# A change to a kernel

A Trainium2 kernel in raw Bass. Each change is traced through the code before it is run; then its result is given, and at the end why.

## The inputs

From the reference program:

~~~python
kernel_name = 'mk_audio_tower_d1_tok_audfeat1024_r4_a05583'
~~~

The reference program's inputs, by name, type and shape:

~~~text
x: float32 [64, 125, 128]
L0_tok_W: float32 [256, 256]
L0_tok_b: float32 [256]
L0_tok_gamma: float32 [256]
L0_tok_beta: float32 [256]
L0_attn_Wq: float32 [256, 256]
L0_attn_Wk: float32 [256, 256]
L0_attn_Wv: float32 [256, 256]
L0_attn_Wo: float32 [256, 256]
L0_ffn_router_w: float32 [256, 4]
L0_ffn_router_b: float32 [4]
L0_ffn_w1: float32 [4, 256, 1024]
L0_ffn_w3: float32 [4, 256, 1024]
L0_ffn_w2: float32 [4, 1024, 256]
~~~

## The kernel

This version passes the check below. Parts that the changes do not touch are left out, as marked.

~~~python
from contextlib import ExitStack
import concourse.bass as bass
from concourse import mybir
F32 = mybir.dt.float32
F32R = mybir.dt.float32r
I32 = mybir.dt.int32
U32 = mybir.dt.uint32
ALU = mybir.AluOpType
ACT = mybir.ActivationFunctionType
AX = mybir.AxisListType
CLIPS, SEQ, HEADS, HD = 64, 64, 16, 16
DM = HEADS * HD
TOKENS = CLIPS * SEQ
TILE = 128
PAIRS = TOKENS // (2 * TILE)
EXPERTS, FF = 4, 1024
KC = DM // 128
R = 32
VW = HD + 1
BLOCK = 512
REGION = TOKENS + BLOCK
BLOCKS = (2 * TOKENS + EXPERTS * (BLOCK - 1)) // BLOCK
ROW = 264
# ... lines 24 to 59 left out
def wait(eng, sem, value):
    if not isinstance(value, int) or value > 0:
        eng.wait_ge(sem, value)
def wait_apart(eng, passed, sem, value):
    wait(eng, sem, value)
    eng.sem_inc(passed, 1)
# ... lines 66 to 76 left out
class Shared:
    def __init__(self, nc, ctx):
        def sb(name, shape, dt=F32):
            return ctx.enter_context(nc.sbuf_tensor(name, shape, dt))
# ... lines 81 to 85 left out
        self.scat_hi = ctx.enter_context(nc.semaphore("scat_hi"))
        self.scat_lo = ctx.enter_context(nc.semaphore("scat_lo"))
# ... lines 88 to 100 left out
def attention_phase(nc, patches, w_tok, vecs, w_qkv, w_o, w_r, consts, w13, w2, out, rows, shared):
    with ExitStack() as ctx:
        def sb(name, shape, dt=F32):
            return ctx.enter_context(nc.sbuf_tensor(name, shape, dt))
        def sem(name):
            return ctx.enter_context(nc.semaphore(name))
        K = sb("K", [128, NCONST])
        wtok = sb("wtok", [128, KC, DM])
# ... lines 109 to 117 left out
        def k(name):
            return K[:, C[name][0]:C[name][1]]
        pt = sb("pt", [128, 2, KC, 128])
# ... lines 121 to 123 left out
        mv1 = sb("mv1", [128, 2, 2])
        sd1 = sb("sd1", [128, 2])
        rs1 = sb("rs1", [128, 2])
        st2 = sb("st2", [128, 2, 6])
        mv2 = sb("mv2", [128, 2, 2])
        sd2 = sb("sd2", [128, 2])
        rs2 = sb("rs2", [128, 2])
        h = [sb(f"h{s}", [128, 2, DM]) for s in range(2)]
        held = [sb(f"held{s}", [128, 2, DM]) for s in range(2)]
        hn = sb("hn", [128, 2, DM])
        hnTh = sb("hnTh", [128, 2, KC, 128], F32R)
        hnTl = sb("hnTl", [128, 2, KC, 128], F32R)
# ... lines 136 to 141 left out
        tk = sb("tk", [128, 2, 8, 128])
# ... lines 143 to 151 left out
        prob = sb("prob", [128, 2, 1024])
        rden = sb("rden", [128, 2, 2, 4, 2])
        an = sb("an", [128, 2, 2, 8, HD])
        ath = sb("ath", [128, 2, 2, 2, 64], F32R)
        atl = sb("atl", [128, 2, 2, 2, 64], F32R)
        x2 = sb("x2", [128, 2, DM])
        st3 = sb("st3", [128, 2, 6])
        mv3 = sb("mv3", [128, 2, 2])
        sd3 = sb("sd3", [128, 2])
        rs3 = sb("rs3", [128, 2])
        xrow = [sb(f"xrow{s}", [128, 2, ROW]) for s in range(2)]
# ... lines 163 to 189 left out
        ihi = sb("ihi", [128, 2, 1], U32)
        ilo = sb("ilo", [128, 2, 1], U32)
# ... lines 192 to 205 left out
        PS = ctx.enter_context(nc.psum_tensor("PS", [128, 8, 512], F32))
        M0, M1, M2, M3, P0, D0, D1, P1 = (PS[:, n, :] for n in range(8))
        DB, PB = (D0, D1), (P0, P1)
        def at_bank(u):
            return P1[:, u * 256:(u + 1) * 256].rearrange("p (c g q) -> p c g q", c=2, g=2)
# ... lines 211 to 218 left out
        S = {n: sem(n) for n in names}
# ... lines 220 to 222 left out
        def _(sp):
# ... lines 224 to 230 left out
            def write_padding():
# ... lines 232 to 237 left out
                                     pad[:, 0:tiles, :]).then_inc(S["pad_out"], 16)
                sp.dma_start(rows[EXPERTS * REGION:EXPERTS * REGION + BLOCK, :].rearrange("(s p) n -> p s n", p=128),
                             pad[:, :, :]).then_inc(S["pad_out"], 16)
            def step(i, par, embed, front, att, back, route):
                if isinstance(i, int) and i == PAIRS:
                    write_padding()
                if embed and not (isinstance(i, int) and i < -1):
                    wait(sp, S["e_done"], i + 2)
                    sp.dma_start(pt[:, :, :, :], patches[i + 2]).then_inc(S["pt_in"], 16)
                if att:
                    wait(sp, S["h_ready"], i + 1)
                    wait(sp, S["x2_ready"], i - 1)
                    sp.dma_start(held[par][:, :, :], h[par][:, :, :]).then_inc(S[f"held_in{par}"], 16)
                if back:
                    wait(sp, S["x2_ready"], i)
                    sp.dma_start(out[bass.ds((i - 1) * 256, 256), :].rearrange("(u p) n -> p u n", p=128),
                                 x2[:, :, :]).then_inc(S["out_stored"], 16)
# ... lines 255 to 259 left out
            sp.wait_ge(S["out_stored"], 16 * PAIRS)
        @block.tensor
        def _(pe):
            pe.wait_ge(S["embed_in"], 16 * 3)
            def distances(a, u):
                if u == 1:
                    wait(pe, S["dist_ready"], 4 * a + 2)
                for j in range(8):
                    mm = pe.matmul(DB[j // 4][:, (j % 4) * 128:(j % 4 + 1) * 128], tk[:, u, j, :],
                                   tq[:, u, j, :, :].rearrange("p g q -> p (g q)"), start=True, stop=True)
                mm.then_inc(S["d_done"], 1)
            def densities(a, u, g):
                if u == 1:
                    wait(pe, S["den_ready"], 4 * a + 2)
                wait(pe, S["ybd_ready"], 4 * a + 4 - 2 * g)
                own = slice(g * 8, g * 8 + 8)
# ... lines 276 to 281 stand in the diff
                wait(pe, S["sq_ready"], 2 * f + u + 1)
                wait(pe, S["v_ready"], 4 * f + 2 * u + 2)
                for m in range(8):
                    mm = pe.transpose(PS[:, 2 * u + m // 4, (m % 4) * 128:(m % 4 + 1) * 128],
                                      aug[:, u, 1, 2 * m:2 * m + 2, :, :].rearrange("p a b c -> p (a b c)"),
                                      k("ident"))
                mm.then_inc(S["tk_done"], 1)
                if att:
                    wait(pe, S["dist_ready"], 4 * a + 3 + u)
                for m in range(8):
                    mm = pe.matmul(DB[u][:, m * 64:(m + 1) * 64],
                                   aug[:, u, 0, 2 * m:2 * m + 2, :, :].rearrange("p a b c -> p (a b c)"),
                                   k("fold"), start=True, stop=True)
                mm.then_inc(S["tq_done"], 1)
            def project(f, u):
                for bank, n0, n1, done in ((2 * u, 0, 2 * DM, "qk_done"), (2 * u + 1, 2 * DM, 3 * DM, "v_done")):
                    for t, (x, w) in enumerate(((hnTh, wqkvh), (hnTh, wqkvl), (hnTl, wqkvh))):
                        if t == 2 and u == 0 and bank == 0:
                            wait(pe, S["hnTl_ready"], f + 1)
                        for c in range(KC):
                            mm = pe.matmul(PS[:, bank, 0:n1 - n0], x[:, u, c, :], w[:, c, n0:n1],
                                           start=(t == 0 and c == 0), stop=(t == 2 and c == KC - 1))
# ... lines 304 to 327 stand in the diff
                    wait(pe, S["xs_ready"], i + 1 if att else PAIRS)
                    wait(pe, S["yl_ready"], i + 1 if att else PAIRS)
# ... lines 330 to 366 stand in the diff
                                              an[:, u, c, :, :].rearrange("p a b -> p (a b)"), k("ident"))
                    mm.then_inc(S["at_done"], 1)
                if att:
                    distances(a, 1)
                    densities(a, 1, 0)
                if back:
                    wait(pe, S["at_ready"], 2 * i)
                    wait(pe, S["atl_ready"], 2 * i)
                    for u in range(2):
                        for t, (x, w) in enumerate(((ath, woh), (ath, wol), (atl, woh))):
                            for g in range(2):
                                mm = pe.matmul(M2[:, u * DM:(u + 1) * DM], x[:, u, g, :, :].rearrange("p c q -> p (c q)"),
                                               w[:, g, :], start=(t == 0 and g == 0), stop=(t == 2 and g == 1))
                    mm.then_inc(S["wo_done"], 1)
                if att:
                    densities(a, 1, 1)
                if front:
                    transpose_factors(f, a, 0, att)
# ... lines 385 to 390 stand in the diff
                        wait(pe, S["den_ready"], 4 * a + 4)
                    for u in range(2):
                        for c in range(KC):
                            mm = pe.transpose(P1[:, (2 * u + c) * 128:(2 * u + c + 1) * 128],
                                              xrow[1 - par][:, u, c * 128:(c + 1) * 128], k("ident"))
                    mm.then_inc(S["xnt_done"], 1)
                    wait(pe, S["xnT_ready"], i)
                    for u in range(2):
                        for c in range(KC):
                            mm = pe.matmul(P1[:, u * 4:u * 4 + 4], xnT[:, u, c, :], wr[:, c, :],
                                           start=(c == 0), stop=(c == KC - 1))
# ... lines 402 to 407 stand in the diff
                                     k("ident"))
                    for u in range(2):
                        mm = pe.matmul(P0[:, 256:320], yb[:, u, :, :, :, :].rearrange("p s a b c -> p (s a b c)"),
                                       k("fold"), start=(u == 0), stop=(u == 1))
                    mm.then_inc(S["xy_done"], 1)
                if back:
# ... lines 414 to 416 left out
                    pe.matmul(P1[:, 16:24], k("tri"), msk, start=True, stop=True)
                    pe.matmul(P1[:, 24:32], k("ones"), msk, start=True, stop=True).then_inc(S["px_done"], 1)
            walk(pe, step)
        @block.vector
        def _(dve):
# ... lines 422 to 439 left out
            def stats(src, st, mv, p, n1, n2, ready, upto):
                dve.wait_ge(ready, upto)
                for u in range(2):
                    last = dve.bn_stats(st[:, u, :], src(u)).then_inc(S[n1], 1)
                wait_apart(dve, S["passed_dve"], S[n1], 2 * p + 2)
                for u in range(2):
                    last = dve.bn_aggr(mv[:, u, :], st[:, u, :]).then_inc(S[n2], 1)
            def inverse(sd, rs, p, n1, n2):
                dve.wait_ge(S[n1], p + 1)
                dve.reciprocal(rs[:, :], sd[:, :]).then_inc(S[n2], 1)
                dve.wait_ge(S[n2], p + 1)
            def densities(a, u):
                for n, half in enumerate((u == 0, u == 1)):
                    half = int(half)
                    dve.wait_ge(S["p_done"], 4 * a + 2 * u + n + 1)
                    if n == 0:
                        wait(dve, S["w_ready"], 2 * a - 1 + u)
                    dve.tensor_scalar(den[:, u, half * 512:(half + 1) * 512], PB[half][:, :], 1e-6, None,
                                      ALU.max).then_inc(S["den_ready"], 1)
            def add_density(a, u):
                dve.wait_ge(S["dist_ready"], 4 * a + 2 * u + 2)
                dve.wait_ge(S["den_ready"], 4 * a + 2 * u + 2)
                dve.tensor_tensor(dsum[:, u, :], dist[:, u, :], den[:, u, :], ALU.add).then_inc(S["dsum_ready"], 1)
            def probabilities(a, u):
                dve.wait_ge(S["e_ready"], 2 * a + u + 1)
                if u == 0:
                    wait(dve, S["av_done"], 2 * a)
                dve.tensor_tensor(prob[:, u, :], dist[:, u, :], den[:, u, :], ALU.mult).then_inc(S["w_ready"], 1)
            def normalise(b, u):
                dve.wait_ge(S["av_done"], 2 * b + u + 1)
                for g in range(2):
                    own = slice(64 * g, 64 * g + 64)
                    den_ps = PS[own, 1 + 2 * u:3 + 2 * u, 0:16 * VW].rearrange(
                        "p k (j c d e) -> p k j c d e", j=4, c=2, d=2)[:, :, :, :, g, HD]
                    dve.reciprocal(rden[own, u, :, :, :], den_ps).then_inc(S["rden_ready"], 1)
                if u == 0:
                    wait(dve, S["at_done"], b)
                for g in range(2):
                    own = slice(64 * g, 64 * g + 64)
                    dve.wait_ge(S["rden_ready"], 4 * b + 2 * u + g + 1)
                    for q in range(2):
                        o_ps = PS[own, 1 + 2 * u + q, 0:16 * VW].rearrange(
                            "p (j c d e) -> p j c d e", j=4, c=2, d=2)[:, :, :, g, 0:HD]
                        dst = an[own, u, :, 4 * q:4 * q + 4, :].rearrange("p c j e -> p j c e")
                        dve.tensor_tensor(dst, o_ps, rden[own, u, q, :, :].unsqueeze(3).to_broadcast([64, 4, 2, HD]),
                                          ALU.mult).then_inc(S["an_ready"], 1)
            def project_out(f, u, par):
                dve.wait_ge(S["v_done"], 2 * f + u + 1)
                for c in range(2):
                    own = slice(64 * c, 64 * c + 64)
                    dve.tensor_copy(v[1 - par][own, u, :, c, :, 0:HD],
                                    PS[own, 2 * u + 1, 0:DM].rearrange("p (j g e) -> p j g e", j=8, g=2))\
                       .then_inc(S["v_ready"], 1)
                dve.wait_ge(S["sq_ready"], 2 * f + u + 1)
                if u == 0:
                    wait(dve, S["xy_done"], f)
                dve.tensor_reduce(nrm[:, u, :, :].rearrange("p a b -> p (a b)"),
                                  sq[:, u, :].rearrange("p (a e) -> p a e", e=HD), AX.X, ALU.add)\
                   .then_inc(S["nrm_ready"], 1)
                dve.wait_ge(S["nrm_ready"], 2 * f + u + 1)
                dve.tensor_scalar(nrm[:, u, 0, :], nrm[:, u, 0, :], 0.25, None, ALU.mult).then_inc(S["nq_ready"], 1)
                dve.wait_ge(S["nq_ready"], 2 * f + u + 1)
                nq = nrm[:, u, 0, :].unsqueeze(2).to_broadcast([128, HEADS, 2])
                nk = nrm[:, u, 1, :].unsqueeze(2).to_broadcast([128, HEADS, 2])
                clip = k("clip").unsqueeze(1).to_broadcast([128, HEADS, 2])
                neg = k("negclip").unsqueeze(1).to_broadcast([128, HEADS, 2])
                dve.tensor_tensor(aug[:, u, 0, :, :, HD], nq, clip, ALU.mult).then_inc(S["aug_ready"], 1)
                dve.tensor_tensor(aug[:, u, 1, :, :, HD + 1], nk, clip, ALU.mult).then_inc(S["aug_ready"], 1)
                for copy in range(2):
                    dve.scalar_tensor_tensor(out=xb[:, u, copy, u, :, :].rearrange("p c h -> p h c"), in0=nk,
                                             scalar=1.0, in1=neg, op0=ALU.subtract, op1=ALU.mult)\
                       .then_inc(S["aug_ready"], 1)
                    dve.scalar_tensor_tensor(out=yb[:, u, copy, u, :, :].rearrange("p c h -> p h c"), in0=nq,
                                             scalar=1.0, in1=neg, op0=ALU.subtract, op1=ALU.mult)\
                       .then_inc(S["aug_ready"], 1)
            def gates(c, par):
                g0 = 5 * c
                dve.wait_ge(S["ex_ready"], c + 1)
                dve.tensor_tensor(mg[:, :, :], ex[:, :, :], mask[par][:, :, :], ALU.mult).then_inc(S["gate_step"], 1)
                dve.wait_ge(S["gate_step"], g0 + 1)
                dve.tensor_reduce(s2[:, :], mg[:, :, :], AX.X, ALU.add).then_inc(S["gate_step"], 1)
                dve.wait_ge(S["gate_step"], g0 + 2)
                dve.reciprocal(r2[:, :], s2[:, :]).then_inc(S["gate_step"], 1)
                dve.wait_ge(S["gate_step"], g0 + 3)
                dve.tensor_tensor(xrow[par][:, :, DM:DM + 4], mg[:, :, :],
                                  r2[:, :].unsqueeze(2).to_broadcast([128, 2, 4]), ALU.mult).then_inc(S["gate_step"], 1)
                dve.tensor_copy(xrow[par][:, :, DM + 4:DM + 5], tokno[:, :].unsqueeze(2)).then_inc(S["gate_step"], 1)
                dve.wait_ge(S["gate_step"], g0 + 5)
                dve.tensor_scalar(tokno[:, :], tokno[:, :], 256.0, None, ALU.add).then_inc(S["tok_step"], 1)
# ... lines 529 to 538 stand in the diff
                    dve.wait_ge(S["const_in"], 16 * 4)
                    dve.tensor_scalar(wqkv[:, :, 0:DM], wqkv[:, :, 0:DM], -2.0, None, ALU.mult).then_inc(S["init_ready"], 1)
                    dve.wait_ge(S["init_ready"], 6)
                    dve.tensor_copy(wqkvh[:, :, :], wqkv[:, :, :]).then_inc(S["init_ready"], 1)
                    dve.tensor_copy(woh[:, :, :], wo[:, :, :]).then_inc(S["init_ready"], 1)
                    dve.wait_ge(S["init_ready"], 8)
                    dve.tensor_tensor(wqkvl[:, :, :], wqkv[:, :, :], wqkvh[:, :, :].bitcast(F32), ALU.subtract)\
                       .then_inc(S["init_ready"], 1)
# ... lines 547 to 598 stand in the diff
                                      rbias[:, :].unsqueeze(1).to_broadcast([128, 2, 4]), ALU.add).then_inc(S["lg_ready"], 1)
                    dve.wait_ge(S["lg_ready"], i)
                    g0 = 4 * b
# ... lines 602 to 609 left out
                    dve.tensor_tensor(gt[:, :, :, :].rearrange("p u i j -> p u (i j)"),
                                      gt[:, :, :, :].rearrange("p u i j -> p u (i j)"),
                                      k("after").unsqueeze(1).to_broadcast([128, 2, 16]), ALU.mult).then_inc(S["gt_ready"], 1)
                    dve.tensor_tensor(ge[:, :, :, :].rearrange("p u i j -> p u (i j)"),
                                      ge[:, :, :, :].rearrange("p u i j -> p u (i j)"),
                                      k("before").unsqueeze(1).to_broadcast([128, 2, 16]), ALU.mult).then_inc(S["ge_ready"], 1)
                    dve.wait_ge(S["gt_ready"], 4 * b + 3)
                    dve.wait_ge(S["ge_ready"], 4 * b + 3)
                    dve.tensor_tensor(gt[:, :, :, :], gt[:, :, :, :], ge[:, :, :, :], ALU.add).then_inc(S["gt_ready"], 1)
                    dve.wait_ge(S["rk_ready"], 2 * b + 1)
                    wait(dve, S["ex_ready"], b)
                    dve.tensor_tensor(lm[:, :, :], lg[:, :, :], m1[:, :, :].to_broadcast([128, 2, 4]), ALU.subtract)\
                       .then_inc(S["lm_ready"], 1)
                    dve.wait_ge(S["gt_ready"], 4 * b + 4)
                    dve.tensor_reduce(rk[:, :, :].rearrange("p u e -> p (u e)"),
                                      gt[:, :, :, :].rearrange("p u i j -> p (u i) j"), AX.X, ALU.add)\
                       .then_inc(S["rk_ready"], 1)
                    dve.wait_ge(S["rk_ready"], 2 * b + 2)
                    wait(dve, S["slot_ready"], 2 * (i - 2))
                    dve.tensor_scalar(mask[1 - par][:, :, :], rk[:, :, :], 1.5, None, ALU.is_lt).then_inc(S["mask_ready"], 1)
# ... lines 630 to 648 stand in the diff
                       .then_inc(S["tkb_ready"], 1)
                    dve.wait_ge(S["xy_done"], f + 1)
                    if att:
                        dve.wait_ge(S["p_done"], 4 * a + 4)
                    xT = P0[:, 0:256].rearrange("p (u n) -> p u n", u=2)
                    yT = P0[:, 256:320]
# ... lines 655 to 657 left out
                    dve.wait_ge(S["xs_hi"], f + 1)
                    dve.tensor_tensor(xs[64:128, :, :], xT[64:128], xs[64:128, :, :].bitcast(F32), ALU.subtract)\
                       .then_inc(S["xs_ready"], 1)
# ... lines 661 to 666 stand in the diff
            def link(ins):
                n[0] += 1
                ins.then_inc(S["tab_step"], 1)
                dve.wait_ge(S["tab_step"], n[0])
            dve.wait_ge(S["slot_step"], 14 * (PAIRS - 1) + 4)
            link(dve.tensor_tensor(cnt[:, :], base[:, :], k("region"), ALU.subtract))
            link(dve.tensor_tensor(cmpb[:, :, :], cnt[:, :].unsqueeze(2).to_broadcast([128, 4, 9]),
                                   k("steps").unsqueeze(1).to_broadcast([128, 4, 9]), ALU.is_gt))
            link(dve.tensor_reduce(nb[:, :], cmpb[:, :, :], AX.X, ALU.add))
            link(dve.tensor_copy(cum[:, 0:1], nb[:, 0:1]))
            for e in range(1, 4):
                link(dve.tensor_tensor(cum[:, e:e + 1], cum[:, e - 1:e], nb[:, e:e + 1], ALU.add))
# ... lines 679 to 700 left out
        def _(act):
            act.wait_ge(S["embed_in"], 16 * 3)
            act.wait_ge(S["zero_ready"], 5)
            def deviation(mv, sd, p, eps, n1, n2, used):
                act.wait_ge(S[n1], 2 * p + 2)
                wait(act, S[used], p)
                act.activation(sd[:, :], mv[:, :, 1], ACT.Sqrt, bias=k(eps)).then_inc(S[n2], 1)
            def distances(a, u):
                act.wait_ge(S["d_done"], 2 * a + u + 1)
                for half in range(2):
                    if half == 0:
                        wait(act, S["w_ready"], 2 * a - 1 + u)
                    act.activation(dist[:, u, half * 512:(half + 1) * 512], DB[half][:, :], ACT.Relu)\
                       .then_inc(S["dist_ready"], 1)
# ... lines 715 to 718 left out
            def split(f, u):
                act.wait_ge(S["qk_done"], 2 * f + u + 1)
                wait(act, S["nrm_ready"], 2 * f + u - 1 if u else 2 * f)
                act.activation(sq[:, u, :], PS[:, 2 * u, :], ACT.Square).then_inc(S["sq_ready"], 1)
# ... lines 723 to 729 left out
            def weights(a, u):
                act.wait_ge(S["c_ready"], 2 * a + u + 1)
                act.activation(dist[:, u, :], dist[:, u, :], ACT.Ln).then_inc(S["ln_ready"], 1)
                act.wait_ge(S["ln_ready"], 2 * a + u + 1)
                act.activation(dist[:, u, :], dist[:, u, :], ACT.Exp, scale=-2.0).then_inc(S["e_ready"], 1)
            def factors(f, a, u, att):
                act.wait_ge(S["tk_done"], 2 * f + u + 1)
                if att and u == 0:
                    act.wait_ge(S["d_done"], 2 * a + 2)
                act.activation(tk[:, u, 0:4, :].rearrange("p a b -> p (a b)"), PS[:, 2 * u, :], ACT.Copy)\
                   .then_inc(S["tka_ready"], 1)
                act.wait_ge(S["tq_done"], 2 * f + u + 1)
                for g in range(2):
                    own = slice(64 * g, 64 * g + 64)
                    act.activation(tq[own, u, :, g, :], DB[u][own, :].rearrange("p (m q) -> p m q", m=8),
                                   ACT.Copy).then_inc(S["tq_ready"], 1)
# ... lines 746 to 759 stand in the diff
                if back:
                    act.wait_ge(S["at_done"], i)
                    wait(act, S["wo_done"], b)
                    for u in range(2):
                        act.activation(ath[:, u, :, :, :].rearrange("p g c q -> p c g q"), at_bank(u), ACT.Copy)\
                           .then_inc(S["at_ready"], 1)
                if att:
                    distances(a, 1)
                if back:
                    deviation(mv3, sd3, b, "eps_ln", "mv3_ready", "sd3_ready", "rs3_ready")
                if front:
                    split(f, 1)
                if back:
                    act.wait_ge(S["xnt_done"], i)
                    wait(act, S["lg_done"], b)
                    act.activation(xnT[:, :, :, :].rearrange("p a b c -> p (a b c)"), P1[:, :], ACT.Copy)\
                       .then_inc(S["xnT_ready"], 1)
# ... lines 777 to 790 stand in the diff
                    wait(act, S["gate_step"], 5 * b)
                    act.activation(ex[:, :, :], lm[:, :, :], ACT.Exp).then_inc(S["ex_ready"], 1)
                    act.wait_ge(S["px_done"], i)
# ... lines 794 to 799 stand in the diff
            pool.wait_ge(S["embed_in"], 16 * 3)
            pool.memset(pad[:, :, :], 0.0).then_inc(S["padzero_ready"], 1)
            for s in range(2):
                pool.memset(xrow[s][:, :, DM + 4:ROW], 0.0).then_inc(S["padzero_ready"], 1)
            pool.wait_ge(S["padzero_ready"], 3)
            pool.tensor_copy(pad[:, :, DM + 4:DM + 5], k("dump").unsqueeze(2)).then_inc(S["pad_ready"], 1)
            def add_roots(a, u):
                pool.wait_ge(S["ra_ready"], 2 * a + u + 1)
                pool.wait_ge(S["rb_ready"], 2 * a + u + 1)
                pool.tensor_tensor(dist[:, u, :], dist[:, u, :], dsum[:, u, :], ALU.add).then_inc(S["c_ready"], 1)
            def step(i, par, embed, front, att, back, route):
                g, f, a, b = i + 2, i + 1, i, i - 1
                if route:
                    c = i - 2
                    s0 = 14 * c
                    pool.wait_ge(S["px_ready"], c + 1)
# ... lines 816 to 827 left out
                    link(6, pool.tensor_tensor(t2[:, :, 0:1], mask[par][:, :, 0:1], mask[par][:, :, 1:2], ALU.add))
                    link(7, pool.tensor_tensor(t2[:, :, 1:2], t2[:, :, 0:1], mask[par][:, :, 2:3], ALU.add))
                    link(8, pool.tensor_tensor(t3[:, :, 0:1], slot[:, :, 1:2], mask[par][:, :, 0:1], ALU.mult))
                    link(9, pool.tensor_tensor(t3[:, :, 1:3], slot[:, :, 2:4], t2[:, :, :], ALU.mult))
                    link(10, pool.tensor_tensor(hi[:, :, :], t3[:, :, 0:1], t3[:, :, 1:2], ALU.add))
                    link(11, pool.tensor_tensor(hi[:, :, :], hi[:, :, :], t3[:, :, 2:3], ALU.add))
                    link(12, pool.tensor_tensor(t2[:, :, :], slot[:, :, 0:2], slot[:, :, 2:4], ALU.add))
                    link(13, pool.tensor_tensor(tot[:, :, :], t2[:, :, 0:1], t2[:, :, 1:2], ALU.add))
                    link(14, pool.tensor_tensor(lo[:, :, :], tot[:, :, :], hi[:, :, :], ALU.subtract))
                    wait(pool, S["scat_hi"], 32 * c)
                    wait_apart(pool, S["passed_pool"], S["scat_lo"], 32 * c)
                    pool.tensor_copy(ihi[:, :, :], hi[:, :, :]).then_inc(S["slot_ready"], 1)
                    pool.tensor_copy(ilo[:, :, :], lo[:, :, :]).then_inc(S["slot_ready"], 1)
# ... lines 841 to 846 stand in the diff
                        .then_inc(S["yg_ready"], 1)
                    pool.wait_ge(S["yg_ready"], g + 1)
                    wait(pool, S["hn_ready"], 2 * (g - 1))
                    if att:
# ... lines 851 to 866 stand in the diff
                        head = K[:, C["head"][0] + g * 8:C["head"][0] + g * 8 + 8].unsqueeze(2).to_broadcast([128, 8, 64])
                        for part, dst, ready in ((yh, ybdh, "yh_ready"), (yl, ybdl, "yl_ready")):
                            pool.wait_ge(S[ready], f + 1)
                            if att:
                                pool.wait_ge(S["p_done"], 4 * a + 4)
                            pool.tensor_tensor(dst[:, own, :], part[:, :].bitcast(F32).unsqueeze(1).to_broadcast([128, 8, 64]),
                                               head, ALU.mult).then_inc(S["ybd_ready"], 1)
            walk(pool, step)
def mixture_phase(nc, rows, w13, w2, consts, out, shared):
    with ExitStack() as ctx:
        def sb(name, shape, dt=F32):
            return ctx.enter_context(nc.sbuf_tensor(name, shape, dt))
        def sem(name):
            return ctx.enter_context(nc.semaphore(name))
        ident = sb("identb", [128, 128])
# ... lines 882 to 898 left out
        PS = ctx.enter_context(nc.psum_tensor("PB", [128, 8, 512], F32))
        names = """ident_in gsel_ready gsum_ready gate_ready tok_ready t_done xh_ready xl_ready wah_ready wal_ready wbh_ready
            wbl_ready h1_done h3_done act1_ready hid_ready hh_ready hl_ready o_done oy_act oy_dve added passed_pool""".split()
        S = {n: sem(n) for n in names}
# ... lines 903 to 960 left out
        def _(pe):
            pe.wait_ge(S["ident_in"], 16)
            def transpose_x(i):
# ... lines 964 to 966 left out
                for c in range(KC):
                    for r in range(4):
                        mm = pe.transpose(PS[:, T + c, r * 128:(r + 1) * 128], xg[:, r, c * 128:(c + 1) * 128],
                                          ident[:, :])
                mm.then_inc(S["t_done"], 1)
            def hidden(i, par, c):
# ... lines 973 to 977 left out
                for w, (bank, used, done) in enumerate(((H1, "act1_ready", "h1_done"), (H3, "hid_ready", "h3_done"))):
                    wait(pe, S[used], n - 1)
                    for m in range(KC):
                        for t, (a, b) in enumerate(((wah, xh[par]), (wah, xl[par]), (wal, xh[par]))):
                            mm = pe.matmul(PS[:, bank + c % 2, :], a[:, c, w, m, :], b[:, m, :],
                                           start=(m == 0 and t == 0), stop=(m == KC - 1 and t == 2))
                    mm.then_inc(S[done], 1)
            def output(i, c):
# ... lines 986 to 993 left out
                for r in range(4):
                    for t, (a, b) in enumerate(((hh, wbh), (hh, wbl), (hl, wbh))):
                        mm = pe.matmul(PS[:, O + r // 2, (r % 2) * DM:(r % 2 + 1) * DM],
# ... lines 997 to 1145 left out
def program(nc, patches, w_tok, vecs, w_qkv, w_o, w_r, w13, w2, consts, out):
    rows = nc.dram_tensor("rows", [EXPERTS * REGION + BLOCK, ROW], F32).ap()
# ... lines 1148 to 1187 left out
~~~

## The check

Each version is built for the chip and then run in the instruction-level simulator with its race detector on. The run must end, and the outputs must be finite and agree with the reference within bounds. A version can fail by a data race, a semaphore race, a deadlock, NaN or inf, wrong values, a read of memory that it has not written, or a refusal by the build. The simulator fills memory that was never written with NaN and refuses most reads of bytes that still belong to an earlier tile. The race detector takes semaphore waits and drains, with what follows from them, as order. Queue order serves between TensorE's matmuls and transposes, except in the row-tile case below; on another engine it does not order a compute instruction's write after an earlier compute instruction's read, whatever the distance. It also counts as data races, when nothing orders them, two engines on one PSUM bank and 32-partition quadrant, reads included; two matmuls from different row tiles of one tiling mode into one bank and quadrant; and two Pool instructions in which different Q7 cores both read or both write the same 16 partitions, the cores being counted from each operand's start partition. A wait on an engine's compute instruction covers its earlier compute instructions. Most reads of SBUF or PSUM bytes last written under another tensor's name are refused, padding included.

## Change 1, to the kernel above

~~~diff
--- before.py
+++ after.py
@@ -276,6 +276,15 @@
                 pe.matmul(PB[g][:, :], xs[:, u, :], ybdh[:, own, :].rearrange("p h q -> p (h q)"), start=True, stop=False)
                 pe.matmul(PB[g][:, :], xs[:, u, :], ybdl[:, own, :].rearrange("p h q -> p (h q)"), start=False, stop=True)\
                   .then_inc(S["p_done"], 1)
+            def attend(b, s, u):
+                wait(pe, S["v_ready"], 4 * (b + 1))
+                wait(pe, S["w_ready"], 2 * b + u + 1)
+                for j in range(8):
+                    bank = PS[:, 1 + 2 * u + j // 4, (j % 4) * 4 * VW:(j % 4 + 1) * 4 * VW]
+                    mm = pe.matmul(bank, prob[:, u, j * 128:(j + 1) * 128],
+                                   v[s][:, u, j, :, :, :].rearrange("p a b c -> p (a b c)"),
+                                   start=True, stop=True)
+                mm.then_inc(S["av_done"], 1)
             def transpose_factors(f, a, u, att):
                 wait(pe, S["aug_ready"], 6 * (2 * f + u + 1))
                 wait(pe, S["data_ready"], 2 * (2 * f + u + 1))
@@ -304,24 +313,6 @@
                     mm.then_inc(S[done], 1)
             def step(i, par, embed, front, att, back, route):
                 g, f, a, b = i + 2, i + 1, i, i - 1
-                if embed:
-                    wait(pe, S["pt_in"], 16 * (g + 1))
-                    wait(pe, S["y_ready"], g)
-                    wait(pe, S["tka_ready"], 2 * f - 1)
-                    for u in range(2):
-                        for c in range(KC):
-                            mm = pe.matmul(M0[:, u * DM:(u + 1) * DM], pt[:, u, c, :], wtok[:, c, :],
-                                           start=(c == 0), stop=(c == KC - 1))
-                    mm.then_inc(S["e_done"], 1)
-                if front:
-                    wait(pe, S["hn_ready"], 2 * f + 2)
-                    wait(pe, S["px_ready"], i - 1)
-                    wait(pe, S["den_ready"], 4 * i)
-                    for u in range(2):
-                        for c in range(KC):
-                            mm = pe.transpose(P1[:, (2 * u + c) * 128:(2 * u + c + 1) * 128],
-                                              hn[:, u, c * 128:(c + 1) * 128], k("ident"))
-                    mm.then_inc(S["ht_done"], 1)
                 if att or back:
                     wait(pe, S["tka_ready"], 2 * (i + 1) if att else 2 * PAIRS)
                     wait(pe, S["tkb_ready"], 2 * (i + 1) if att else 2 * PAIRS)
@@ -330,37 +321,39 @@
                 if att:
                     wait(pe, S["tq_ready"], 4 * a + 4)
                     distances(a, 0)
-                    if front:
-                        wait(pe, S["hnTl_ready"], f + 1)
-                    else:
-                        wait(pe, S["px_ready"], i - 1)
+                    wait(pe, S["px_ready"], i - 1)
                     densities(a, 0, 1)
                     densities(a, 0, 0)
                 if back:
-                    wait(pe, S["v_ready"], 4 * i)
-                    for u in range(2):
-                        wait(pe, S["w_ready"], 2 * b + u + 1)
-                        if u == 1 and att:
-                            wait(pe, S["den_ready"], 4 * a + 2)
-                        for j in range(8):
-                            bank = PS[:, 1 + 2 * u + j // 4, (j % 4) * 4 * VW:(j % 4 + 1) * 4 * VW]
-                            mm = pe.matmul(bank, prob[:, u, j * 128:(j + 1) * 128],
-                                           v[1 - par][:, u, j, :, :, :].rearrange("p a b c -> p (a b c)"),
-                                           start=True, stop=True)
-                        mm.then_inc(S["av_done"], 1)
+                    attend(b, 1 - par, 0)
+                if front:
+                    wait(pe, S["hn_ready"], 2 * f + 2)
+                    if att:
+                        wait(pe, S["den_ready"], 4 * a + 2)
+                    for u in range(2):
+                        for c in range(KC):
+                            mm = pe.transpose(P1[:, (2 * u + c) * 128:(2 * u + c + 1) * 128],
+                                              hn[:, u, c * 128:(c + 1) * 128], k("ident"))
+                    mm.then_inc(S["ht_done"], 1)
+                if back:
+                    if att:
+                        wait(pe, S["den_ready"], 4 * a + 2)
+                    attend(b, 1 - par, 1)
                 if front:
                     wait(pe, S["hnT_ready"], f + 1)
                     if isinstance(i, int) and i < 0:
                         pe.wait_ge(S["const_in"], 16 * 4)
                         pe.wait_ge(S["init_ready"], 10)
-                    if embed:
-                        wait(pe, S["y_ready"], g + 1)
                     if back:
                         wait(pe, S["an_ready"], 8 * b + 4)
                     project(f, 0)
                 if back:
                     wait(pe, S["an_ready"], 8 * i)
                     wait(pe, S["px_ready"], i - 1)
+                    if front:
+                        wait(pe, S["hnTl_ready"], f + 1)
+                    if att:
+                        wait(pe, S["den_ready"], 4 * a + 2)
                     for u in range(2):
                         for c in range(2):
                             mm = pe.transpose(P1[:, (2 * u + c) * 128:(2 * u + c + 1) * 128],
@@ -385,6 +378,14 @@
                     if back:
                         wait(pe, S["x2_ready"], i)
                     project(f, 1)
+                if embed:
+                    wait(pe, S["pt_in"], 16 * (g + 1))
+                    wait(pe, S["den_ready"], 4 * f)
+                    for u in range(2):
+                        for c in range(KC):
+                            mm = pe.matmul(P0[:, u * DM:(u + 1) * DM], pt[:, u, c, :], wtok[:, c, :],
+                                           start=(c == 0), stop=(c == KC - 1))
+                    mm.then_inc(S["e_done"], 1)
                 if back:
                     wait(pe, S["xn_ready"], 2 * i)
                     if att:
@@ -402,6 +403,8 @@
                     mm.then_inc(S["lg_done"], 1)
                 if front:
                     transpose_factors(f, a, 1, att)
+                    if embed:
+                        wait(pe, S["y_ready"], g + 1)
                     wait_apart(pe, S["passed_pe"], S["den_ready"], 4 * a + 4 if att else 0)
                     for u in range(2):
                         pe.transpose(P0[:, u * 128:(u + 1) * 128], xb[:, u, :, :, :, :].rearrange("p s a b c -> p (s a b c)"),
@@ -529,10 +532,59 @@
                 dve.wait_ge(S["tok_step"], c + 1)
             def step(i, par, embed, front, att, back, route):
                 g, f, a, b = i + 2, i + 1, i, i - 1
+                if front:
+                    stats(lambda u: h[1 - par][:, u, :], st2, mv2, f, "st2_ready", "mv2_ready", S["h_ready"], f + 1)
+                if front:
+                    inverse(sd2, rs2, f, "sd2_ready", "rs2_ready")
+                    wait(dve, S["ht_done"], f)
+                    for u in range(2):
+                        dve.tensor_scalar(hn[:, u, :], h[1 - par][:, u, :], mv2[:, u, 0:1], rs2[:, u:u + 1],
+                                          ALU.subtract, ALU.mult).then_inc(S["hn_ready"], 1)
+                if att:
+                    densities(a, 0)
+                    add_density(a, 0)
+                if back:
+                    normalise(b, 0)
+                if front:
+                    dve.wait_ge(S["hnT_ready"], f + 1)
+                    dve.tensor_tensor(hnTl[:, :, :, :].rearrange("p a b c -> p (a b c)"), P1[:, :],
+                                      hnTh[:, :, :, :].rearrange("p a b c -> p (a b c)").bitcast(F32), ALU.subtract)\
+                       .then_inc(S["hnTl_ready"], 1)
+                if back:
+                    normalise(b, 1)
+                if route:
+                    gates(i - 2, par)
+                if back:
+                    for u in range(2):
+                        dve.wait_ge(S["at_ready"], 2 * b + 2)
+                        dve.tensor_tensor(atl[:, u, :, :, :].rearrange("p g c q -> p c g q"), at_bank(u),
+                                          ath[:, u, :, :, :].bitcast(F32).rearrange("p g c q -> p c g q"), ALU.subtract)\
+                           .then_inc(S["atl_ready"], 1)
+                if front:
+                    project_out(f, 0, par)
+                if back:
+                    dve.wait_ge(S["wo_done"], i)
+                    wait(dve, S["out_stored"], 16 * (i - 1))
+                    dve.wait_ge(S[f"held_in{1 - par}"], 8 * (b - 1 + par) + 16)
+                    dve.tensor_tensor(x2[:, :, :], M2[:, :].rearrange("p (u n) -> p u n", u=2), held[1 - par][:, :, :],
+                                      ALU.add).then_inc(S["x2_ready"], 1)
+                    stats(lambda u: x2[:, u, :], st3, mv3, b, "st3_ready", "mv3_ready", S["x2_ready"], i)
+                if back:
+                    inverse(sd3, rs3, b, "sd3_ready", "rs3_ready")
+                    wait(dve, S["scat_hi"], 32 * (i - 2))
+                    wait(dve, S["scat_lo"], 32 * (i - 2))
+                    for u in range(2):
+                        dve.tensor_scalar(xrow[1 - par][:, u, 0:DM], x2[:, u, :], mv3[:, u, 0:1], rs3[:, u:u + 1],
+                                          ALU.subtract, ALU.mult).then_inc(S["xn_ready"], 1)
+                if att:
+                    densities(a, 1)
+                    add_density(a, 1)
+                if front:
+                    project_out(f, 1, par)
                 if embed:
                     dve.wait_ge(S["e_done"], g + 1)
                     wait(dve, S["yg_ready"], g)
-                    dve.tensor_tensor(y[:, :, :], M0[:, :].rearrange("p (u n) -> p u n", u=2),
+                    dve.tensor_tensor(y[:, :, :], P0[:, :].rearrange("p (u n) -> p u n", u=2),
                                       vec[:, 0:1, :].to_broadcast([128, 2, DM]), ALU.add).then_inc(S["y_ready"], 1)
                     stats(lambda u: y[:, u, :], st1, mv1, g, "st1_ready", "mv1_ready", S["y_ready"], g + 1)
                 if isinstance(i, int) and i < -1:
@@ -547,52 +599,11 @@
                     dve.tensor_tensor(wol[:, :, :], wo[:, :, :], woh[:, :, :].bitcast(F32), ALU.subtract)\
                        .then_inc(S["init_ready"], 1)
                 if front:
-                    dve.wait_ge(S["hnT_ready"], f + 1)
-                    dve.tensor_tensor(hnTl[:, :, :, :].rearrange("p a b c -> p (a b c)"), P1[:, :],
-                                      hnTh[:, :, :, :].rearrange("p a b c -> p (a b c)").bitcast(F32), ALU.subtract)\
-                       .then_inc(S["hnTl_ready"], 1)
-                if att:
-                    densities(a, 0)
-                    add_density(a, 0)
-                if back:
-                    normalise(b, 0)
-                    normalise(b, 1)
-                if embed:
-                    inverse(sd1, rs1, g, "sd1_ready", "rs1_ready")
-                    for u in range(2):
-                        dve.tensor_scalar(y[:, u, :], y[:, u, :], mv1[:, u, 0:1], rs1[:, u:u + 1], ALU.subtract,
-                                          ALU.mult).then_inc(S["yn_ready"], 1)
-                if route:
-                    gates(i - 2, par)
-                if back:
-                    for u in range(2):
-                        dve.wait_ge(S["at_ready"], 2 * b + 2)
-                        dve.tensor_tensor(atl[:, u, :, :, :].rearrange("p g c q -> p c g q"), at_bank(u),
-                                          ath[:, u, :, :, :].bitcast(F32).rearrange("p g c q -> p c g q"), ALU.subtract)\
-                           .then_inc(S["atl_ready"], 1)
-                if front:
-                    project_out(f, 0, par)
-                if back:
-                    dve.wait_ge(S["wo_done"], i)
-                    wait(dve, S["out_stored"], 16 * (i - 1))
-                    dve.wait_ge(S[f"held_in{1 - par}"], 8 * (b - 1 + par) + 16)
-                    dve.tensor_tensor(x2[:, :, :], M2[:, :].rearrange("p (u n) -> p u n", u=2), held[1 - par][:, :, :],
-                                      ALU.add).then_inc(S["x2_ready"], 1)
-                    stats(lambda u: x2[:, u, :], st3, mv3, b, "st3_ready", "mv3_ready", S["x2_ready"], i)
-                if back:
-                    inverse(sd3, rs3, b, "sd3_ready", "rs3_ready")
-                    wait(dve, S["scat_hi"], 32 * (i - 2))
-                    wait(dve, S["scat_lo"], 32 * (i - 2))
-                    for u in range(2):
-                        dve.tensor_scalar(xrow[1 - par][:, u, 0:DM], x2[:, u, :], mv3[:, u, 0:1], rs3[:, u:u + 1],
-                                          ALU.subtract, ALU.mult).then_inc(S["xn_ready"], 1)
-                if att:
-                    densities(a, 1)
-                    add_density(a, 1)
-                if front:
-                    project_out(f, 1, par)
-                if embed:
-                    stats(lambda u: h[par][:, u, :], st2, mv2, g, "st2_ready", "mv2_ready", S["h_ready"], g + 1)
+                    dve.wait_ge(S["tk_done"], 2 * f + 1)
+                    if att:
+                        dve.wait_ge(S["d_done"], 2 * a + 2)
+                    dve.tensor_copy(tk[:, 0, 4:8, :], M1[:, :].rearrange("p (m n) -> p m n", m=4))\
+                       .then_inc(S["tkb_ready"], 1)
                 if back:
                     dve.wait_ge(S["lg_done"], i)
                     dve.tensor_tensor(lg[:, :, :], P1[:, 0:8].rearrange("p (u e) -> p u e", u=2),
@@ -630,19 +641,10 @@
                     dve.tensor_copy(ge[:, 0, 0, 0:1], k("one")).then_inc(S["ge_ready"], 1)
                     dve.wait_ge(S["ge_ready"], 4 * b + 4)
                 if embed:
-                    inverse(sd2, rs2, g, "sd2_ready", "rs2_ready")
-                    wait(dve, S["ht_done"], g)
-                    for u in range(2):
-                        dve.tensor_scalar(hn[:, u, :], h[par][:, u, :], mv2[:, u, 0:1], rs2[:, u:u + 1],
-                                          ALU.subtract, ALU.mult).then_inc(S["hn_ready"], 1)
-                if att:
-                    probabilities(a, 0)
-                if front:
-                    dve.wait_ge(S["tk_done"], 2 * f + 1)
-                    if att:
-                        dve.wait_ge(S["d_done"], 2 * a + 2)
-                    dve.tensor_copy(tk[:, 0, 4:8, :], M1[:, :].rearrange("p (m n) -> p m n", m=4))\
-                       .then_inc(S["tkb_ready"], 1)
+                    inverse(sd1, rs1, g, "sd1_ready", "rs1_ready")
+                    for u in range(2):
+                        dve.tensor_scalar(y[:, u, :], y[:, u, :], mv1[:, u, 0:1], rs1[:, u:u + 1], ALU.subtract,
+                                          ALU.mult).then_inc(S["yn_ready"], 1)
                 if front:
                     dve.wait_ge(S["tk_done"], 2 * f + 2)
                     dve.tensor_copy(tk[:, 1, 4:8, :], M3[:, :].rearrange("p (m n) -> p m n", m=4))\
@@ -661,6 +663,7 @@
                     dve.wait_ge(S["yh_ready"], f + 1)
                     dve.tensor_tensor(yl[:, :], yT, yh[:, :].bitcast(F32), ALU.subtract).then_inc(S["yl_ready"], 1)
                 if att:
+                    probabilities(a, 0)
                     probabilities(a, 1)
             walk(dve, step)
             n = [0]
@@ -746,14 +749,15 @@
             def step(i, par, embed, front, att, back, route):
                 g, f, a, b = i + 2, i + 1, i, i - 1
                 if front:
+                    deviation(mv2, sd2, f, "eps_ln", "mv2_ready", "sd2_ready", "rs2_ready")
+                if att:
+                    distances(a, 0)
+                if front:
                     act.wait_ge(S["ht_done"], f + 1)
                     wait(act, S["v_done"], 2 * f)
                     act.activation(hnTh[:, :, :, :].rearrange("p a b c -> p (a b c)"), P1[:, :], ACT.Copy)\
                        .then_inc(S["hnT_ready"], 1)
-                if embed:
-                    deviation(mv1, sd1, g, "eps_tok", "mv1_ready", "sd1_ready", "rs1_ready")
-                if att:
-                    distances(a, 0)
+                if att:
                     roots(a, 0)
                 if front:
                     split(f, 0)
@@ -777,14 +781,10 @@
                 if att:
                     roots(a, 1)
                 if embed:
-                    deviation(mv2, sd2, g, "eps_ln", "mv2_ready", "sd2_ready", "rs2_ready")
+                    deviation(mv1, sd1, g, "eps_tok", "mv1_ready", "sd1_ready", "rs1_ready")
                 act.preload_act_table_set("natural_log_exp_and_others")
                 if front:
                     factors(f, a, 0, att)
-                if att:
-                    weights(a, 0)
-                    weights(a, 1)
-                if front:
                     factors(f, a, 1, att)
                 if back:
                     act.wait_ge(S["lm_ready"], i)
@@ -794,6 +794,9 @@
                     wait(act, S["slot_ready"], 2 * b)
                     act.activation(px[:, :, :, :].rearrange("p a b c -> p (a b c)"), P1[:, 16:32], ACT.Copy)\
                        .then_inc(S["px_ready"], 1)
+                if att:
+                    weights(a, 0)
+                    weights(a, 1)
             walk(act, step)
         @block.gpsimd
         def _(pool):
@@ -841,6 +844,16 @@
                     pool.wait_ge(S["slot_ready"], 2 * c + 2)
                 if att:
                     add_roots(a, 0)
+                if route:
+                    if isinstance(c, int) and c == PAIRS - 1:
+                        pool.wait_ge(S["pad_out"], 16 * (2 * EXPERTS + 1))
+                    wait_apart(pool, S["passed_pool"], S["gate_step"], 5 * c + 5)
+                    for u in range(2):
+                        for ix, done in ((ihi, "scat_hi"), (ilo, "scat_lo")):
+                            pool.indirect_dma_start(rows[:, :], bass.IndirectOffsetOnAxis(ap=ix[:, u, :], axis=0),
+                                                    xrow[par][:, u, :], None).then_inc(S[done], 16)
+                if att:
+                    add_roots(a, 1)
                 if embed:
                     pool.wait_ge(S["yn_ready"], 2 * g + 2)
                     pool.tensor_tensor(yg[:, :, :], y[:, :, :], vec[:, 1:2, :].to_broadcast([128, 2, DM]), ALU.mult)\
@@ -851,16 +864,6 @@
                         wait(pool, S[f"held_in{par}"], 8 * (a - par) + 16)
                     pool.tensor_tensor(h[par][:, :, :], yg[:, :, :], vec[:, 2:3, :].to_broadcast([128, 2, DM]),
                                        ALU.add).then_inc(S["h_ready"], 1)
-                if route:
-                    if isinstance(c, int) and c == PAIRS - 1:
-                        pool.wait_ge(S["pad_out"], 16 * (2 * EXPERTS + 1))
-                    wait_apart(pool, S["passed_pool"], S["gate_step"], 5 * c + 5)
-                    for u in range(2):
-                        for ix, done in ((ihi, "scat_hi"), (ilo, "scat_lo")):
-                            pool.indirect_dma_start(rows[:, :], bass.IndirectOffsetOnAxis(ap=ix[:, u, :], axis=0),
-                                                    xrow[par][:, u, :], None).then_inc(S[done], 16)
-                if att:
-                    add_roots(a, 1)
                 if front:
                     for g in (1, 0):
                         own = slice(g * 8, g * 8 + 8)
~~~

### Trace

1. Diff, in order.
 - PE gets `attend(b, s, u)`: banks 1+2u and 2+2u, `v`, `prob`, `av_done`.
 - PE drops the embed matmul on M0 and the early `hn` transposes.
 - PE places the transposes (P1, `ht_done`) between `attend` 0 and `attend` 1, and adds `hnTl_ready` and `den_ready` waits before the `an` transposes.
 - PE puts embed on P0 after `project(f, 1)`, with `y_ready` awaited before the xb/yb transposes.
 - DVE moves st2/mv2/`hn` to the next step's start (index f, `h[1 - par]`). It moves hnTl between the two `normalise` calls, y later (from P0), the first `tk` copy earlier, and `inverse(sd1)`, yn and `probabilities(a, 0)` later.
 - ACT moves the two deviations, and `weights` to the end.
 - Pool moves scatter and `add_roots(a, 1)` ahead of yn/yg/h.

2. Bank map: M0..M3 = 0..3, P0 = 4, D0 = 5, D1 = 6, P1 = 7. `attend` u=0 writes 1 and 2; u=1 writes 3 and 4, hence P0. Question: is P0 free for u=1? `densities(a, 0, 0)` filled it, and DVE reads half 1 then half 0, giving counts 4a+1 and 4a+2. `wait(pe, S["den_ready"], 4 * a + 2)` covers both. At i=PAIRS (no att), P0 last held the last density of pair PAIRS-1, whose `den_ready` precedes the awaited `w_ready`. Closed.

3. Embed on P0, g = i+2.
 - i=-2: `den_ready` target -4, no wait; the bank is fresh.
 - i=-1: target 0; P0 holds pair 0's embed result. PE has already waited `hn_ready` 2, which follows `h_ready` 1, yn and so the y read. Ordered.
 - i=0: target 4. P0 held xT/yT of f=0, covered by `xs_ready`/`yl_ready` at the step's start, then densities of pair 0, covered by 4.
 - Middle i=5: `attend(4, .., 1)` in P0 is read by `normalise(4, 1)`, covered by `an_ready` 8*5 before the `an` transposes. `densities(5, 1, 0)` is covered by `den_ready` 24.
 After it, the xb transposes wait `y_ready` g+1. Every embed step except i=-2 has front, so that wait is present. The accumulation groups for u=0 and u=1 run one after the other on separate columns, so a second start harms no open sum; the Trainium skill's PSUM page has start clear bits, not data.

4. P1 at i=5: `densities(5, 0, 1)` follows `px_ready` 4, the last P1 read of step 4. The removed `hnTl_ready` wait raises a question: could pair 5's hnTl read (step 4) be open? `project(f, 0)` in step 4 waits `hnTl_ready` f+1 before its third term. No. For i=0 `px_ready` gives no wait, but the same project wait at i=-1 serves.
 The `hn` transposes then wait `den_ready` 4a+2, ending DVE's read. ACT reads P1 after `ht_done`, DVE after `hnT_ready`, and the `an` transposes wait `hnTl_ready` f+1. With !front and att they wait `den_ready`. No two engines meet on bank 7.

5. Banks 0 to 3. `project(f, 0)` writes 0 and 1; bank 1 held `attend` 0, whose reads end at `an_ready` 8b+4. M0 no longer holds embed, so the dropped `y_ready` wait goes with its cause. Old factors in 0..3 are covered by `tka_ready`/`tkb_ready` 2(i+1). Bank 2 holds `attend` 0 until `an_ready` 8i, then `wo`, read by x2; `project(f, 1)` waits `x2_ready` i. Held.

6. `h` parity. At i=-2 (par 0) Pool writes `h[0]` for pair 0; at i=-1 `h[1 - par]` is `h[0]`, f=0. At i=0 Pool rewrites `h[0]` for g=2: `hn_ready` 2*(2-1)=2 is pair 0's pair of increments, made at i=-1, and `held_in0` 16 covers the DMA read. Middle i=5: target 12, pairs 0..5, and slot 1's last pair is 5. Exact.

7. DVE write-after-read, which queue order does not supply. mv2 for f is overwritten after `hn` of f-1 read it: PE waited `hn_ready` 2f in the former step, `ht_done` followed, ACT waited it, and DVE waited `hnT_ready` f in that step. Ordered. st2: ACT saw `mv2_ready`, and DVE waited `sd2_ready`. `hn` itself waits `ht_done` f. `y` waits `yg_ready` g, which follows yn and with it the mv1 and rs1 reads. `prob` waits `av_done` 2a. The `tk[:, 0, 4:8]` copy keeps its `d_done` 2a+2 wait and still precedes the u=1 copy.

8. Pool: yg for g is written after the h op of g-1 read it. DVE's step start waits `h_ready` f+1 = g, and Pool later waits `yn_ready` from DVE. Ordered. Scatter keeps `gate_step` 5c+5 and its index waits; nothing between it and its old place wrote `xrow[par]`, `ihi` or `ilo`.

9. Cycle search for middle i.
 - DVE starts on `h_ready` (Pool, end of step i-1) and `sd2_ready` (ACT's first item), and `hn` needs only the old `ht_done`.
 - PE: distances, densities, `attend` 0, then `hn_ready`, available.
 - DVE: den, `normalise(b, 0)` on `av_done` 2b+1, already issued before the transposes; hnT from ACT after `distances(a, 0)`.
 - `attend` 1 precedes DVE's `normalise(b, 1)`.
 - PE's embed needs `den_ready` 4a+4, which DVE reaches after x2 and xn, both fed earlier by PE's `wo`.
 - DVE's `project_out(f, 1)` needs `project(f, 1)`, before embed on PE; then `e_done`.
 - ACT's `xnT` and `roots(a, 1)` precede `deviation(mv1)`, whose statistics need `e_done`.
 - PE's lg needs xnT, earlier on ACT.
 - PE's `transpose_factors(f, a, 1)`, xy and px need `y_ready` and mask, all before DVE's `e_ready` wait.
 - ACT's px precedes `weights`; DVE's probabilities come last. Pool's `add_roots` stands before its yn wait.
 No cycle. SP's `e_done` i+2 refers to the previous step's embed, so `pt` arrives.

10. Ends. i=PAIRS-2 has front but no embed: no embed read, no `y_ready` wait. i=PAIRS-1 has no front: `px_ready` and `den_ready` still guard P1. i=PAIRS: `attend` runs on `w_ready` 2*PAIRS. Hidden `walk` and some DVE reads are left out, yet their printed counters keep their totals.

11. ACT: `deviation(mv1)` stays before `preload_act_table_set`; the functions run after it are Copy, Exp and Ln. `dist` reuse waits `w_ready` 2a-1+u, still met after `weights` moved. No shape or allocation grew.

12. Nothing stays open. The riskiest new access is embed into P0, shared with `attend` 1, densities and xT/yT; `wait(pe, S["den_ready"], 4 * f)` after `an_ready` 8i, and `y_ready` g+1 behind it, close it. The forecast is a pass.

Verdict before the run: it passes the check (chance of passing: 84 in 100).

### Result

The version failed with a data race.

~~~text
RaceCondition: Single-core race (core 0)
READ(pt) without proper synchronization with prior op WRITE(pt) that updates pt_in to 64, but this READ only waited on pt_in >= 48. The prior op is SDMA packets on HWDGE queue of SP (qSPDynamicHW) engines 0,1,2,3,4,5,6,7,8,9,10,11,12,13,14,15 (#11 on engine 0).
Prior Instruction I-67 :  SP DMACopy wait:S[e_done]>=3 out=[dt.float32@pt_set:[[512, 128], [1, 512]]] in=[dt.float32@in_patches_set+196608:[[512, 128], [1, 512]]] queue=qSPDynamicHW mode=Copy oob_is_err=True cce_op=AluOpType.bypass single_packet=False ant_dge_precooked=True  update:S[pt_in]+=16
Current Instruction I-609 :  PE Matmult wait:S[den_ready]>=8 out=[dt.float32@PS_set+2048:[[4096, 128], [1, 256]]] in=[dt.float32@wtok_set:[[512, 128], [1, 256]], dt.float32@pt_set:[[512, 128], [1, 128]]] start_tensor_calc=True stop_tensor_calc=False tile_size=(128, 128) tile_position=(0, 0) 
~~~

## Trying a fix

The message: the `pt` copy at `e_done` >= 3 is SP's step i=1, raising `pt_in` to 64. The reading matmul's `den_ready` >= 8 is 4 * f with i=1, so `16 * (g + 1)` should give 64, yet 48 is the most waited. PE's `step` sets g = i + 2 = 3, but the `back` block's `for g in range(2):` around `wo` rebinds it to 1. Change 1 moved embed below that loop, so the wait asks for 32; 48 dates from i=0, which has no `back`. The moved `wait(pe, S["y_ready"], g + 1)` shrinks likewise to 2. A repair can keep g equal to i + 2 for both waits. Renaming the loop variable cures both at the source. Pool's `for g in (1, 0):` follows its last embed use.

~~~diff
--- before.py
+++ after.py
@@ -368,7 +368,7 @@
                     for u in range(2):
                         for t, (x, w) in enumerate(((ath, woh), (ath, wol), (atl, woh))):
-                            for g in range(2):
-                                mm = pe.matmul(M2[:, u * DM:(u + 1) * DM], x[:, u, g, :, :].rearrange("p c q -> p (c q)"),
-                                               w[:, g, :], start=(t == 0 and g == 0), stop=(t == 2 and g == 1))
+                            for half in range(2):
+                                mm = pe.matmul(M2[:, u * DM:(u + 1) * DM], x[:, u, half, :, :].rearrange("p c q -> p (c q)"),
+                                               w[:, half, :], start=(t == 0 and half == 0), stop=(t == 2 and half == 1))
                     mm.then_inc(S["wo_done"], 1)
                 if att:
~~~

At i=1 the embed wait becomes `pt_in` >= 64, and the P0 transposes wait for `y_ready` 4, so neither `pt` nor P0 is touched early. The `wo` operands and flags stay the same. The stronger `y_ready` wait could close a cycle, but DVE reaches y after `project_out(f, 1)`, which needs only earlier PE work. A second fault hidden by this early stop, in the moved statistics or in left-out lines, is the main risk. Chance of passing: 83 in 100.

The patched version passed the check.

The pass confirms that the rename orders the `pt` read after its copy; the patched version was not run on a chip. It cures the fault and gives up nothing of the change. Both waits were mended by one rename, so the `y_ready` part is not proven alone. The forecast's `project_out(f, 1)`, "which needs only earlier PE work", is false: it also waits `sq_ready`, which ACT raises in `split`.

## Why change 1 failed

The deciding rule is Python's function scope, seen in the code: a `for` loop leaves its variable bound for the rest of `step`. Before the change the order of the text protected both waits, since the embed block and `wait(pe, S["y_ready"], g + 1)` stood above the `wo` loop. On a chip, the Trainium skill's DMA page has only the full semaphore count mean that all data has landed, so PE could multiply stale rows. With the short `y_ready` wait, no other printed wait holds the xb transposes behind DVE's read of P0.

The trace in hindsight. Step 3 accepted "the xb transposes wait `y_ready` g+1" and took `g` as i+2 there, which is false in a step with `back`. Step 9's "so `pt` arrives" is right that SP issues the DMA, but it does not show that PE waits for it. Step 12 then rested its pass on that `y_ready` wait. No step evaluated the `pt_in` wait at its new place; running i=1 by hand past the `ath`/`atl` matmuls would have shown that the wait asks for 32 where the copy for pair 3 raises `pt_in` to 64. Step 8 did not check Pool's `for g in (1, 0):` either; it is harmless, since Pool's uses of the pair number stand above it. The bank and density counts in steps 3 to 5 hold on recount.

To carry over. When a block is moved down inside a Python step function, check each name it uses for rebinding by a loop it now follows, and evaluate its waits in the first step where that loop runs.
